# A change to a kernel

A Trainium2 kernel in raw Bass. Each change is traced through the code before it is run; then its result is given, and at the end why.

## The inputs

From the reference program:

~~~python
kernel_name = 'mk_conv_attn_hybrid_d2_conv_nhwc256_r2_bd814d'
~~~

The reference program's inputs, by name, type and shape:

~~~text
x: float32 [4, 32, 32, 128]
L0_conv_Wq: float32 [128, 128]
L0_conv_Wk: float32 [128, 128]
L0_conv_Wv: float32 [128, 128]
L0_conv_w_lr: float32 [128]
L0_conv_w_forget: float32 [128]
L0_conv_w_eta: float32 [128]
L0_conv_w1_0: float32 [128, 256]
L0_conv_w2_0: float32 [256, 128]
L0_conv_w1_1: float32 [128, 256]
L0_conv_w2_1: float32 [256, 128]
L1_attn_Wt: float32 [128, 32]
L1_attn_Wx: float32 [128, 32]
L1_attn_bh: float32 [32]
L1_attn_Wa: float32 [32, 1]
L1_attn_ba: float32 [1]
L1_ffn_Wr: float32 [128, 8]
L1_ffn_br: float32 [8]
L1_ffn_ln_g: float32 [8, 128]
L1_ffn_ln_b: float32 [8, 128]
L1_ffn_W1: float32 [8, 128, 512]
L1_ffn_b1: float32 [8, 512]
L1_ffn_W2: float32 [8, 512, 128]
L1_ffn_b2: float32 [8, 128]
~~~

## The kernel

This version passes the check below. Parts that the changes do not touch are left out, as marked.

~~~python
from contextlib import ExitStack
import concourse.bass as bass
from concourse import mybir
F32 = mybir.dt.float32
BF16 = mybir.dt.bfloat16
ALU = mybir.AluOpType
ACT = mybir.ActivationFunctionType
AX = mybir.AxisListType
B, T, C, D = 4, 32, 32, 128
S = T * C
NT = B * S // 128
DE = 256
NC_E = DE // 128
U = 32
WIN = 32
# ... lines 16 to 20 left out
C_ID, C_MEAN, C_GRP, C_BAND, C_EDGE, C_RANK, C_SEL = 0, 128, 256, 384, 544, 800, 808
C_ALL = C_SEL + 512
PARAMS = ("21", "11", "10", "20")
def prepare(nc, st, sb, inp, consts):
    sem = lambda name: st.enter_context(nc.semaphore(name))
# ... lines 26 to 28 left out
    with ExitStack() as ctx:
        xs = ctx.enter_context(nc.sbuf_tensor("xs", [128, T, 128], F32))
        xf = sb["vs"][:, :, :].rearrange("p t (b c) -> p t b c", b=B)
        xg = ctx.enter_context(nc.sbuf_tensor("xg", [128, T, B, C], F32))
        proj = ctx.enter_context(nc.sbuf_tensor("proj", [128, T, NP], F32))
        wcat = ctx.enter_context(nc.sbuf_tensor("wcat", [128, NP], F32))
        bst = ctx.enter_context(nc.sbuf_tensor("bst", [128, B, 2, 6], F32))
        mv = ctx.enter_context(nc.sbuf_tensor("mv", [128, B, 2], F32))
        me = ctx.enter_context(nc.sbuf_tensor("me", [128, B, 2], F32))
        ge = ctx.enter_context(nc.sbuf_tensor("ge", [128, B, 2], F32))
        gvar = ctx.enter_context(nc.sbuf_tensor("gvar", [128, B], F32))
        gsd = ctx.enter_context(nc.sbuf_tensor("gsd", [128, B], F32))
        grs = ctx.enter_context(nc.sbuf_tensor("grs", [128, B], F32))
        gneg = ctx.enter_context(nc.sbuf_tensor("gneg", [128, B], F32))
        ss = ctx.enter_context(nc.sbuf_tensor("ss", [128, T, 2], F32))
        sn = ctx.enter_context(nc.sbuf_tensor("sn", [128, T, 2], F32))
        sig = ctx.enter_context(nc.sbuf_tensor("sig", [128, 3, T], F32))
        ps = [ctx.enter_context(nc.psum_tensor(f"pp{i}", [128, 512], F32)) for i in range(8)]
# ... lines 47 to 57 left out
        with nc.Block() as block:
            @block.sync
            def _(sp):
                xv = inp["x"].rearrange("b t c d -> b c t d")
                for b in range(B):
                    sp.dma_start(xs[32 * b:32 * b + 32, :, :], xv[b]).then_inc(load_x, 16)
                sp.dma_start(sb["cst"][:, :], consts).then_inc(load_c, 16)
                sp.dma_start(sb["x1"][:, :, :], inp["x"].rearrange("b t c d -> (b t c) d").rearrange("(n p) d -> p n d", p=128)).then_inc(sb["load_xb"], 16)
            @block.scalar
            def _(act):
# ... lines 68 to 76 left out
                for g in range(T // 4):
                    act.wait_ge(xt_done, g + 1)
                    nc.scalar.copy(xf[:, 4 * g:4 * g + 4, :, :].rearrange("p t b c -> p (t b c)"), ps[g % 4][:, :]).then_inc(xf_ready, 1)
# ... lines 80 to 84 left out
                def k_turned(g):
                    act.wait_ge(qk_turned, 2 * g + 2)
                    nc.scalar.copy(sb["kf"][:, 4 * g:4 * g + 4, :].rearrange("p t n -> p (t n)"), ps[6 + g % 2][:, :]).then_inc(qk_ready, 1)
                for t in range(T):
                    act.wait_ge(proj_done, t + 1)
                    nc.scalar.copy(proj[:, t, :], ps[t % 4][:, 0:NP]).then_inc(proj_ready, 1)
# ... lines 91 to 102 left out
                for h in range(2):
                    act.wait_ge(dot_done, h + 1)
                    nc.scalar.mul(sb["kdot"][:, 16 * h:16 * h + 16, :].rearrange("p t c -> p (t c)"), ps[h][:, :], float(C))
                act.wait_ge(load_p, 16 * 4)
            @block.tensor
            def _(pe):
                cst = sb["cst"]
                ident = cst[:, C_ID:C_ID + 128]
                pe.wait_ge(load_c, 16)
                pe.wait_ge(load_x, 64)
                for t in range(T):
                    if t % 4 == 0 and t >= 16:
                        pe.wait_ge(xf_ready, t // 4 - 3)
                    i = nc.tensor.transpose(ps[(t // 4) % 4][:, 128 * (t % 4):128 * (t % 4) + 128], xs[:, t, :], ident)
# ... lines 117 to 120 left out
                nc.tensor.matmul(ps[7][:, 0:2 * B], cst[:, C_GRP:C_GRP + 128],
# ... lines 122 to 124 left out
                for t in range(T):
                    if t >= 4:
                        pe.wait_ge(proj_ready, t - 3)
                    nc.tensor.matmul(ps[t % 4][:, 0:NP], xg[:, t, :, :].rearrange("p b c -> p (b c)"), wcat[:, :],
                                     start=True, stop=True).then_inc(proj_done, 1)
                pe.wait_ge(sig_ready, 1)
                for b in range(B):
                    nc.tensor.matmul(ps[3][:, 64 * b:64 * b + 64], cst[:, C_SEL + 128 * b:C_SEL + 128 * b + 128],
                                     sig[:, 1:3, :].rearrange("p g t -> p (g t)"), start=True, stop=True)
                nc.tensor.matmul(ps[3][:, 256:256 + T], cst[:, C_MEAN:C_MEAN + 128], sig[:, 0, :],
                                 start=True, stop=True).then_inc(gate_done, 1)
                def dots(g):
                    pe.wait_ge(qk_ready, min(g + 2, T // 4))
                    pe.wait_ge(k_pad, 1)
                    for t in range(4 * g, 4 * g + 4):
                        for b in range(B):
                            m = nc.tensor.matmul(ps[t // 16][32 * b:32 * b + 32, 32 * (t % 16):32 * (t % 16) + 32],
# ... lines 142 to 144 left out
                for g in range(T // 4):
# ... lines 146 to 148 left out
                    for j in range(2):
                        if g >= 2:
                            pe.wait_ge(q_copied, g - 1)
                        for i in range(4):
                            t = 4 * g + i
                            src = proj[:, t, 0:128] if j == 0 else sb["ktok"][:, t, :]
                            m = nc.tensor.transpose(ps[4 + 2 * j + g % 2][:, 128 * i:128 * i + 128], src, ident)
# ... lines 156 to 160 left out
            def _(pool):
# ... lines 162 to 167 left out
                nc.gpsimd.tensor_tensor(sb["vs"][:, T // 2:T, :], proj[:, T // 2:T, 256:384], sb["coef"][:, T // 2:T, 8:9].to_broadcast([128, T // 2, 128]), ALU.mult)
            @block.vector
            def _(dve):
# ... lines 171 to 183 left out
                for b in range(B):
                    i = nc.vector.scalar_tensor_tensor(out=me[:, b, 1:2], in0=mv[:, b, 0:1], scalar=mv[:, b, 0:1],
                                                       in1=mv[:, b, 1:2], op0=ALU.mult, op1=ALU.add)
                i.then_inc(gn_chain, 1)
                dve.wait_ge(gn_sum, 1)
                nc.vector.tensor_copy(ge[:, :, :].rearrange("p b s -> p (b s)"), ps[7][:, 0:2 * B]).then_inc(gn_chain, 1)
                dve.wait_ge(gn_chain, 4)
                for b in range(B):
                    i = nc.vector.tensor_scalar(gvar[:, b:b + 1], ge[:, b, 0:1], ge[:, b, 0:1], -1.0, ALU.mult, ALU.mult)
# ... lines 193 to 199 left out
                nc.vector.scalar_tensor_tensor(out=gneg[:, :], in0=ge[:, :, 0], scalar=-1.0, in1=grs[:, :],
                                               op0=ALU.mult, op1=ALU.mult).then_inc(gn_step, 1)
                dve.wait_ge(gn_step, 3)
                for b in range(B):
                    nc.vector.tensor_scalar(xg[:, :, b, :], xf[:, :, b, :], grs[:, b:b + 1], gneg[:, b:b + 1],
                                            ALU.mult, ALU.add).then_inc(xg_ready, 1)
                for c in range(NCK):
# ... lines 207 to 214 left out
                    nc.vector.tensor_tensor(proj[:, st_, 0:128], proj[:, st_, 0:128], sn[:, st_, 0:1].to_broadcast([128, CH, 128]), ALU.mult)
                    nc.vector.tensor_tensor(sb["ktok"][:, st_, :], proj[:, st_, 128:256], sn[:, st_, 1:2].to_broadcast([128, CH, 128]), ALU.mult).then_inc(qk_normed, 1)
                dve.wait_ge(gate_done, 1)
                gates = ps[3][:, 0:256].rearrange("p (b g t) -> p b g t", b=B, g=2)
                for b in range(B):
                    nc.vector.tensor_copy(sb["coef"][:, :, b], gates[:, b, 1, :])
                    nc.vector.tensor_scalar(sb["coef"][:, :, 4 + b], gates[:, b, 0, :], -1.0, 1.0, ALU.mult, ALU.add)
                nc.vector.tensor_scalar(sb["coef"][:, :, 8], ps[3][:, 256:256 + T], -MAX_LR * 2.0 / (C * D), None, ALU.mult).then_inc(coef_ready, 1)
                dve.wait_ge(coef_ready, 1)
                dve.wait_ge(v_less, NCK)
                nc.vector.tensor_tensor(sb["vs"][:, 0:T // 2, :], proj[:, 0:T // 2, 256:384], sb["coef"][:, 0:T // 2, 8:9].to_broadcast([128, T // 2, 128]), ALU.mult)
                for g in range(T // 4):
                    dve.wait_ge(qk_turned, 2 * g + 1)
                    nc.vector.tensor_copy(sb["qf"][:, :, 4 * g:4 * g + 4, :].rearrange("p b t c -> p t b c"),
                                          ps[4 + g % 2][:, :].rearrange("p (t b c) -> p t b c", t=4, b=B)).then_inc(q_copied, 1)
def learn(nc, st, sb):
    sem = lambda name: st.enter_context(nc.semaphore(name))
    with ExitStack() as ctx:
        def buf(name, shape):
            return ctx.enter_context(nc.sbuf_tensor("l_" + name, shape, F32))
# ... lines 235 to 246 left out
        def bank(name, n=1):
            return ctx.enter_context(nc.psum_tensor("lp_" + name, [128, 512 * n], F32))
# ... lines 249 to 277 left out
        def rotated(engine, forward, backward):
# ... lines 279 to 282 left out
            backward(T - 1, last=True)
            forward(T - 1, steps=False)
        with nc.Block() as block:
            @block.gpsimd
            def _(pool):
                def per_batch(x, n):
                    return x[:, :].rearrange("p (b a) -> p b a", a=1).to_broadcast([128, B, n])
# ... lines 290 to 293 left out
                def keep_of(t, k):
                    for h in range(2):
                        pool.wait_ge(w_ready[k], t * 2 + h + 1)
                        nc.gpsimd.tensor_tensor(KW[k][:, half(h), :], W[k][:, half(h), :],
                                                keep[:, half(h)].rearrange("p (b a) -> p b a", a=1).to_broadcast([128, 2, 256]),
                                                ALU.mult).then_inc(kept[k], 1)
                def scaled(dst, gate):
                    return nc.gpsimd.tensor_tensor(dst[:, :].rearrange("p (b c) -> p b c", b=B),
                                                   kx[:, :].rearrange("p (b c) -> p b c", b=B), per_batch(gate, C), ALU.mult)
                def forward(p, grads=True, steps=True):
# ... lines 304 to 307 left out
                    if steps:
# ... lines 309 to 313 left out
                        nc.gpsimd.tensor_tensor(sk[:, :].rearrange("p (b c) -> p b c", b=B), sb["kdot"][:, bass.ds(t, 1), :].to_broadcast([128, B, C]),
                                                sb["cst"][:, C_MEAN:C_MEAN + 128].rearrange("p (b c) -> p b c", b=B), ALU.mult).then_inc(sk_ready, 1)
# ... lines 316 to 334 left out
                def backward(t, last=False):
# ... lines 336 to 345 left out
            def _(act):
# ... lines 347 to 357 left out
                def feature(t, n, dst, width, scale=None):
                    act.wait_ge(turned, t * 6 + n)
                    if scale is None:
                        nc.scalar.copy(dst[:, :], ps_t[:, 0:width]).then_inc(gf_ready, 1)
                    else:
                        nc.scalar.mul(dst[:, :], ps_t[:, 0:width], scale).then_inc(gf_ready, 1)
                def wt(t, n, k, h):
                    act.wait_ge(wt_done, t * 6 + n)
                    nc.scalar.copy(flat(WT[k][:, half(h), :]), wt_bank(k, h)).then_inc(wt_ready, 1)
# ... lines 367 to 388 left out
                def backward(t, last=False):
# ... lines 390 to 404 left out
                for k in ("20", "21"):
                    for b in range(B):
                        i = nc.scalar.copy(W[k][:, b, :], sb["first" + k][:, :])
# ... lines 408 to 411 left out
            def _(dve):
                def momentum(t, k, n, batches):
# ... lines 414 to 416 left out
                    for b in batches:
                        i = nc.vector.scalar_tensor_tensor(out=M[k][:, b, :], in0=M[k][:, b, :], scalar=eta[:, b:b + 1],
                                                           in1=ps_g[b][:, 0:256], op0=ALU.mult, op1=ALU.add)
                        if b % 2:
                            i.then_inc(mom_ready, 1)
                def update(t, k, n):
                    dve.wait_ge(keep_in, t + 1)
                    for b in range(B):
                        dve.wait_ge(mom_ready, mom(t, n, b // 2))
                        i = nc.vector.scalar_tensor_tensor(out=W[k][:, b, :], in0=W[k][:, b, :], scalar=keep[:, b:b + 1],
                                                           in1=M[k][:, b, :], op0=ALU.mult, op1=ALU.add)
                        if b % 2:
                            i.then_inc(w_ready[k], 1)
                def slope_in(t, l, p):
                    dve.wait_ge(sq_ready, t * 2 + l + 1)
                    nc.vector.scalar_tensor_tensor(out=u[l][:, :], in0=q[l][:, :], scalar=1.0, in1=p[:, 0:256],
                                                   op0=ALU.add, op1=ALU.mult)
                    nc.vector.scalar_tensor_tensor(out=dd[l][:, :], in0=q[l][:, :], scalar=1.0 / 3.0, in1=p[:, 0:256],
                                                   op0=ALU.add, op1=ALU.mult).then_inc(u_ready[l], 1)
                def slope_out(t, l, p):
                    dve.wait_ge(tanh_ready[l], t * 2 + 2)
                    dve.wait_ge(u_ready[l], t + 1)
                    nc.vector.scalar_tensor_tensor(out=v[l][:, :], in0=p[:, 0:256], scalar=-1.0, in1=dd[l][:, :],
                                                   op0=ALU.add, op1=ALU.mult).then_inc(slope_ready[l], 1)
                    dve.wait_ge(slope_ready[l], t * 2 + 1)
                    nc.vector.scalar_tensor_tensor(out=gp[l][:, :], in0=v[l][:, :], scalar=-3.0 * GELU_C, in1=p[:, 256:512],
                                                   op0=ALU.mult, op1=ALU.add).then_inc(slope_ready[l], 1)
                def slope_times(t, l, p, n):
                    dve.wait_ge(slope_ready[l], t * 2 + 2)
                    dve.wait_ge(mm_done, t * 7 + n)
                    nc.vector.scalar_tensor_tensor(out=da[l][:, :], in0=gp[l][:, :], scalar=1.0, in1=p[:, 0:256],
                                                   op0=ALU.add, op1=ALU.mult).then_inc(chain, 1)
                def forward(p, grads=True, steps=True):
# ... lines 450 to 453 left out
                    if steps:
# ... lines 455 to 458 left out
                        nc.vector.scalar_tensor_tensor(out=hv[:, :], in0=ps_h[:, 0:128], scalar=lr, in1=step_of(t, "vs"),
                                                       op0=ALU.mult, op1=ALU.add).then_inc(chain, 1)
# ... lines 461 to 467 left out
                def backward(t, last=False):
                    dve.wait_ge(mm_done, t * 7 + Y)
                    dve.wait_ge(chain, t * 6 + K_HV)
                    nc.vector.scalar_tensor_tensor(out=dp[:, :], in0=ps_h[:, 0:128], scalar=lr, in1=hv[:, :],
                                                   op0=ALU.mult, op1=ALU.add).then_inc(chain, 1)
# ... lines 473 to 488 left out
            def _(pe):
                ident = sb["cst"][:, C_ID:C_ID + 128]
# ... lines 491 to 501 left out
                def turn(x, width):
                    for h in range(width // 128):
                        i = nc.tensor.transpose(ps_t[:, 128 * h:128 * h + 128], x[:, 128 * h:128 * h + 128], ident)
                    i.then_inc(turned, 1)
                def turn_w(k, h):
                    for j in range(4):
                        i = nc.tensor.transpose(wt_bank(k, h)[:, 128 * j:128 * j + 128],
                                                W[k][:, 2 * h + j // 2, 128 * (j % 2):128 * (j % 2) + 128], ident)
# ... lines 510 to 556 left out
                def backward(t, last=False):
# ... lines 558 to 582 left out
                    if not last:
# ... lines 584 to 588 left out
                    if not last:
# ... lines 590 to 594 left out
def read_out(nc, st, sb, inp):
    sem = lambda name: st.enter_context(nc.semaphore(name))
    with ExitStack() as ctx:
        def buf(name, shape):
            return ctx.enter_context(nc.sbuf_tensor("r_" + name, shape, F32))
# ... lines 600 to 604 left out
        ps_a0, ps_a1 = (ctx.enter_context(nc.psum_tensor("rp_a" + n, [128, 1024], F32)) for n in "01")
        ps_h, ps_z, ps_x = (ctx.enter_context(nc.psum_tensor("rp_" + n, [128, 512], F32)) for n in "hzx")
# ... lines 607 to 614 left out
        with nc.Block() as block:
# ... lines 616 to 630 left out
            def _(pe):
                ident = sb["cst"][:, C_ID:C_ID + 128]
                for k in range(N + 4):
# ... lines 634 to 653 left out
                        pe.wait_ge(wf_ready, 3)
                        pe.wait_ge(h_ready, n + 1)
                        if n >= 1:
                            pe.wait_ge(g1_ready, n)
                        for h in range(2):
                            i = nc.tensor.matmul(ps_a1[:, 512 * h:512 * h + 512], wf["11"][:, 128 * h:128 * h + 128], h1[n % 4][:, :],
                                                 start=True, stop=True)
                        i.then_inc(a1_done, 1)
                    if 3 <= k <= N + 2:
                        n = k - 3
                        pe.wait_ge(wf_ready, 4)
                        pe.wait_ge(g1_ready, n + 1)
                        if n >= 1:
                            pe.wait_ge(z_ready, n)
                        for h in range(2):
                            i = nc.tensor.matmul(ps_z[:, :], wf["21"][:, 128 * h:128 * h + 128], g1[n % 2][:, 512 * h:512 * h + 512],
                                                 start=h == 0, stop=h == 1)
                        i.then_inc(z_done, 1)
                    if 4 <= k:
                        n = k - 4
                        pe.wait_ge(z_ready, n + 1)
                        if n >= 1:
                            pe.wait_ge(x1_ready, n)
                        for i in range(4):
                            m = nc.tensor.transpose(ps_x[:, 128 * i:128 * i + 128], z[n % 2][:, 128 * i:128 * i + 128], ident)
                        m.then_inc(x_done, 1)
            @block.vector
            def _(dve):
                for i, k in enumerate(order):
                    w = wf[k]
                    nc.vector.tensor_reduce(w[:, :], sb["w" + k][:, :, :].rearrange("p b n -> p n b"), AX.X, ALU.add).then_inc(wf_sum, 1)
                    dve.wait_ge(wf_sum, i + 1)
                    nc.vector.tensor_scalar(w[:, :], w[:, :], 1.0 / B, None, ALU.mult).then_inc(wf_ready, 1)
                for k in range(1, N + 5):
                    if k <= N:
                        n = k - 1
                        dve.wait_ge(h_done, n + 1)
                        if n >= 4:
                            dve.wait_ge(a1_done, n - 3)
                            dve.wait_ge(z_ready, n - 3)
                        nc.vector.tensor_tensor(h1[n % 4][:, :], ps_h[:, :], q(n), ALU.add).then_inc(h_ready, 1)
                    if 3 <= k <= N + 2:
                        n = k - 3
                        dve.wait_ge(z_done, n + 1)
                        dve.wait_ge(h_ready, n + 1)
                        if n >= 2:
                            dve.wait_ge(x_done, n - 1)
                        nc.vector.tensor_tensor(z[n % 2][:, :], ps_z[:, :], h1[n % 4][:, :], ALU.add).then_inc(z_ready, 1)
                    if 4 <= k <= N + 3:
                        n = k - 4
                        dve.wait_ge(x_done, n + 1)
                        dve.wait_ge(sb["load_xb"], 16)
                        x1 = sb["x1"][:, 4 * n:4 * n + 4, :].rearrange("p t f -> p (t f)")
                        nc.vector.tensor_tensor(x1, ps_x[:, :], x1, ALU.add).then_inc(x1_ready, 1)
                    if 5 <= k:
                        n = k - 5
                        dve.wait_ge(x1_ready, n + 1)
                        for i in range(4):
                            m = nc.vector.bn_stats(bst[:, 4 * n + i, :], sb["x1"][:, 4 * n + i, :])
                        m.then_inc(st_ready, 1)
                        dve.wait_ge(st_ready, n + 1)
                        for i in range(4):
                            m = nc.vector.bn_aggr(sb["mv"][:, 4 * n + i, :], bst[:, 4 * n + i, :])
                        m.then_inc(mv_ready, 1)
def attend(nc, st, sb, inp):
    sem = lambda name: st.enter_context(nc.semaphore(name))
    HALF = WIN // 2
    QL, QN = WIN - 1, (WIN - 1) + S + WIN
    R = 8
    GR = WIN // 4
    SPAN = S + WIN
    NTB = S // 128
    with ExitStack() as ctx:
        def buf(name, shape):
# ... lines 728 to 734 stand in the diff
        hs = [buf(f"h{i}", [128, SPAN]) for i in range(R)]
        wag = buf("wag", [128, GR, 32])
# ... lines 737 to 749 stand in the diff
        ve, std_ready, rstd_ready, xl_ready = sem("t_ve"), sem("t_std"), sem("t_rstd"), sem("t_xl")
        xl_turned, xlf_ready = sem("t_turn"), sem("t_xlf")
        qk_done, qk_ready = sem("t_qk"), sem("t_qkr")
        sum_ready = [sem("t_sumv"), sem("t_sump")]
        tanh_ready, e_done = sem("t_tanh"), sem("t_edone")
        soft, exp_ready = sem("t_soft"), sem("t_exp")
        am_ready, at_done, at_ready, v_done = sem("t_am"), sem("t_at"), sem("t_atr"), sem("t_v")
# ... lines 757 to 762 stand in the diff
        def on_pool(i):
            return i % 3 == 2
        def nth(i):
            return sum(on_pool(k) == on_pool(i) for k in range(i + 1))
        def add(ns, eng, i):
            if i >= R:
                eng.wait_ge(e_done, (i - R) // 4 + 1)
            s0, t0 = starts(order[i])
            nc_out = hs[i % R][:, :].rearrange("p (g i) -> p g i", i=WIN)
            qv = qp[:, QL + t0:QL + t0 + SPAN].rearrange("p (g i) -> p g i", i=WIN)
            k0 = HALF + s0
            kv = kp[:, k0:k0 + SPAN - WIN + 1:WIN].rearrange("p (g a) -> p g a", a=1).to_broadcast([128, SPAN // WIN, WIN])
            ns.tensor_tensor(nc_out, qv, kv, ALU.add).then_inc(sum_ready[on_pool(i)], 1)
        with nc.Block() as block:
            @block.sync
            def _(sp):
                sp.dma_start(wt[:, :], inp["L1_attn_Wt"]).then_inc(load, 16)
                sp.dma_start(wx[:, :], inp["L1_attn_Wx"]).then_inc(load, 16)
                for b in range(B):
                    sp.dma_start(bh[32 * b:32 * b + 32, :], inp["L1_attn_bh"].rearrange("(u a) -> u a", a=1)).then_inc(load, 16)
                sp.dma_start(ba[:, :], inp["L1_attn_ba"].partition_broadcast(128)).then_inc(load, 16)
                sp.wait_ge(wa_clear, 1)
                for b in range(B):
                    sp.dma_start(wa[32 * b:32 * b + 32, b:b + 1], inp["L1_attn_Wa"]).then_inc(load_wa, 16)
                sp.wait_ge(cleared, 2)
# ... lines 788 to 800 stand in the diff
                pool.wait_ge(wa_clear, 2)
                for r in range(GR):
                    m = nc.gpsimd.tensor_copy(wag[:, r, B * r:B * r + B], wa[:, :])
                m.then_inc(wag_ready, 1)
                pool.wait_ge(qk_ready, 2)
                for i in range(WIN):
                    if on_pool(i):
                        add(nc.gpsimd, pool, i)
            @block.scalar
            def _(act):
                act.wait_ge(ve, 1)
                nc.scalar.activation(std[:, :], std[:, :], ACT.Sqrt).then_inc(std_ready, 1)
                for g in range(NT // 4):
                    act.wait_ge(xl_turned, g + 1)
                    nc.scalar.copy(xlf[:, 512 * g:512 * g + 512], ps[g % 2][:, :]).then_inc(xlf_ready, 1)
                act.wait_ge(cleared, 4)
                act.wait_ge(load, 16 * 7)
                for h in range(2):
                    act.wait_ge(qk_done, 2 * h + 1)
                    nc.scalar.activation(qp[:, QL + 512 * h:QL + 512 * h + 512], ps[2 + h][:, :], ACT.Identity, bias=bh[:, 0:1])
                    act.wait_ge(qk_done, 2 * h + 2)
                    nc.scalar.copy(kp[:, HALF + 512 * h:HALF + 512 * h + 512], ps[4 + h][:, :]).then_inc(qk_ready, 1)
                for i in range(WIN):
                    act.wait_ge(sum_ready[on_pool(i)], nth(i))
                    t0 = -starts(order[i])[1]
                    nc.scalar.activation(hs[i % R][:, t0:t0 + S], hs[i % R][:, t0:t0 + S], ACT.Tanh).then_inc(tanh_ready, 1)
                act.wait_ge(e_done, GR)
                for h in range(2):
                    nc.scalar.copy(es[:, 512 * h:512 * h + 512], ps_e[:, 512 * h:512 * h + 512]).then_inc(es_ready, 1)
                act.wait_ge(soft, 3)
                nc.scalar.activation(e[:, :, :, :], e[:, :, :, :], ACT.Exp).then_inc(exp_ready, 1)
                for n in range(NTB):
                    act.wait_ge(at_done, n + 1)
# ... lines 834 to 840 stand in the diff
                for g in range(NT // 4):
                    pe.wait_ge(xl_ready, 4 * g + 4)
                    if g >= 2:
                        pe.wait_ge(xlf_ready, g - 1)
                    for i in range(4):
                        m = nc.tensor.transpose(ps[g % 2][:, 128 * i:128 * i + 128], xl[:, 4 * g + i, :], ident)
                    m.then_inc(xl_turned, 1)
                pe.wait_ge(load, 16 * 7)
                pe.wait_ge(xlf_ready, NT // 4)
                for h in range(2):
                    for w, o in ((wt, 2), (wx, 4)):
                        for b in range(B):
                            m = nc.tensor.matmul(ps[o + h][32 * b:32 * b + 32, :], w[:, :], xlf[:, 1024 * b + 512 * h:1024 * b + 512 * h + 512],
                                                 start=True, stop=True)
                        m.then_inc(qk_done, 1)
                pe.wait_ge(wag_ready, 1)
                for r in range(GR):
                    pe.wait_ge(tanh_ready, 4 * r + 4)
                    for h in range(2):
                        for g in range(4):
                            i = 4 * r + g
                            t0 = -starts(order[i])[1] + 512 * h
                            m = nc.tensor.matmul(ps_e[32 * g:32 * g + 32, 512 * h:512 * h + 512], wag[:, r, :],
                                                 hs[i % R][:, t0:t0 + 512], start=r == 0, stop=r == GR - 1)
                    m.then_inc(e_done, 1)
                pe.wait_ge(es_ready, 2)
# ... lines 867 to 873 stand in the diff
                        n = k
                        pe.wait_ge(am_ready, n + 1)
                        if n >= 2:
# ... lines 877 to 895 stand in the diff
                mv = sb["mv"]
                nc.vector.tensor_scalar(std[:, :], mv[:, :, 1], 1e-5, None, ALU.add).then_inc(ve, 1)
                dve.wait_ge(std_ready, 1)
                nc.vector.reciprocal(rstd[:, :], std[:, :]).then_inc(rstd_ready, 1)
                dve.wait_ge(rstd_ready, 1)
                for n in range(NT):
                    nc.vector.tensor_scalar(xl[:, n, :], sb["x1"][:, n, :], mv[:, n, 0:1], rstd[:, n:n + 1],
                                            ALU.subtract, ALU.mult).then_inc(xl_ready, 1)
                dve.wait_ge(qk_ready, 2)
                for i in range(WIN):
                    if not on_pool(i):
                        add(nc.vector, dve, i)
                dve.wait_ge(et_done, 1)
                edge = sb["cst"][:, C_EDGE:C_EDGE + NTB * WIN].rearrange("p (n j) -> p n j", j=WIN)
                pe_ = ps_e[:, :].rearrange("p (n j b) -> p n b j", n=NTB, b=B)
                for b in range(B):
                    m = nc.vector.scalar_tensor_tensor(out=e[:, :, b, :], in0=pe_[:, :, b, :], scalar=ba[:, 0:1], in1=edge,
                                                       op0=ALU.add, op1=ALU.add)
                m.then_inc(soft, 1)
                dve.wait_ge(soft, 1)
                er = e[:, :, :, :].rearrange("p n b j -> p (n b) j")
                bc = mx[:, :].rearrange("p (n a) -> p n a", a=1).to_broadcast([128, NTB * B, WIN])
                nc.vector.tensor_reduce(mx[:, :], er, AX.X, ALU.max).then_inc(soft, 1)
                dve.wait_ge(soft, 2)
                nc.vector.tensor_tensor(er, er, bc, ALU.subtract).then_inc(soft, 1)
                dve.wait_ge(exp_ready, 1)
                nc.vector.tensor_reduce(mx[:, :], er, AX.X, ALU.add).then_inc(soft, 1)
                dve.wait_ge(soft, 4)
                nc.vector.reciprocal(mx[:, :], mx[:, :]).then_inc(soft, 1)
# ... lines 925 to 944 stand in the diff
                        dve.wait_ge(x2_ready, n + 1)
                        for b in range(B):
                            m = nc.vector.bn_stats(bst[:, NTB * b + n, :], sb["x1"][:, NTB * b + n, :])
                        m.then_inc(st_ready, 1)
                        dve.wait_ge(st_ready, n + 1)
                        for b in range(B):
                            m = nc.vector.bn_aggr(mv[:, NTB * b + n, :], bst[:, NTB * b + n, :])
                        m.then_inc(mv_ready, 1)
                dve.wait_ge(mv_ready, NTB)
def experts(nc, st, sb, inp, out):
    sem = lambda name: st.enter_context(nc.semaphore(name))
    NH = H // 128
    with ExitStack() as ctx:
        def buf(name, shape, dt=F32):
            return ctx.enter_context(nc.sbuf_tensor("f_" + name, shape, dt))
        def split(name, shape):
            return [buf(name + part, shape, BF16) for part in ("_hi", "_lo")]
        std, r1, v2, s2, r12 = (buf(n, [128, NT]) for n in ("std", "r1", "v2", "s2", "r12"))
        xn = buf("xn", [128, 8, 128])
        xnf = buf("xnf", [128, NT * 128])
        wr, br = buf("wr", [128, E]), buf("br", [128, E])
        lg, key, sel, ex, lg2 = (buf(n, [128, NT, E]) for n in ("lg", "key", "sel", "ex", "lg2"))
        m1, mk = buf("m1", [128, NT]), buf("mk", [128, NT])
        wt8 = buf("wt8", [E, NT * 128])
        b2 = buf("b2", [E, 128])
        NROW = 2 * E + E * NH
        HB = NT * E
        rowp, colp = buf("rowp", [NROW, 128]), buf("colp", [128, NROW])
        lng, lnb, b1t = colp[:, 0:E], colp[:, E:2 * E], colp[:, 2 * E:NROW].rearrange("p (e h) -> p e h", h=NH)
        w1 = [buf(f"w1{i}", [128, H]) for i in range(2)]
        w1g = [buf(f"w1g{i}", [128, H]) for i in range(2)]
        w1s, w2s = [split(f"w1s{i}", [128, H]) for i in range(2)], [split(f"w2s{i}", [128, NH, 128]) for i in range(2)]
        xs = split("xs", [128, NT * 128])
        hs = [split(f"hs{i}", [128, NH, 512]) for i in range(2)]
        w2 = [buf(f"w2{i}", [128, NH, 128]) for i in range(2)]
        hb = [buf(f"hb{i}", [128, NH]) for i in range(2)]
        hh = [buf(f"hh{i}", [128, NH, 512]) for i in range(2)]
        PRODUCTS = ((0, 0), (0, 1), (1, 0))
        ps_h = [ctx.enter_context(nc.psum_tensor(f"fp_h{i}", [128, 512], F32)) for i in range(4)]
        ps_y = [ctx.enter_context(nc.psum_tensor(f"fp_y{i}", [128, 512], F32)) for i in range(2)]
        ps_r, ps_b = (ctx.enter_context(nc.psum_tensor("fp_" + n, [128, 512], F32)) for n in "rb")
        x_hi, x_lo, w_hi, w_lo, h_hi, h_lo = (sem("f_" + n) for n in ("xhi", "xlo", "whi", "wlo", "hhi", "hlo"))
        load, load_w, stored = sem("f_load"), [sem("f_lw0"), sem("f_lw1")], sem("f_out")
        nrm, sq1 = sem("f_nrm"), sem("f_sq")
        xn_ready, xn_turned, xnf_ready = sem("f_xn"), sem("f_turn"), sem("f_xnf")
        lg_done, rt, ex_ready = sem("f_lg"), sem("f_rt"), sem("f_ex")
        shares = sem("f_shares")
        wt_done, wt_ready, bt_done, bt_used = sem("f_wt"), sem("f_wtr"), sem("f_bt"), sem("f_btu")
        w_ready, hb_done, hb_ready = sem("f_w"), sem("f_hbd"), sem("f_hb")
        h_done, h_ready, y_done, y_used = sem("f_h"), sem("f_hr"), sem("f_y"), sem("f_yu")
        h_lo_first = sem("f_hlo0")
        col_done, col_ready = sem("f_cold"), sem("f_col")
        NCH = S * B // 512
        NN = E * NCH
        def split_done(engine, n):
            if n == 0:
                engine.wait_ge(h_lo_first, 2)
            else:
                engine.wait_ge(h_lo, 2 * n)
        with nc.Block() as block:
            @block.sync
            def _(sp):
                sp.dma_start(wr[:, :], inp["L1_ffn_Wr"]).then_inc(load, 16)
                sp.dma_start(br[:, :], inp["L1_ffn_br"].partition_broadcast(128)).then_inc(load, 16)
                sp.dma_start(b2[:, :], inp["L1_ffn_b2"]).then_inc(load, 16)
                sp.dma_start(rowp[0:E, :], inp["L1_ffn_ln_g"]).then_inc(load, 16)
                sp.dma_start(rowp[E:2 * E, :], inp["L1_ffn_ln_b"]).then_inc(load, 16)
                sp.dma_start(rowp[2 * E:NROW, :], inp["L1_ffn_b1"].rearrange("e (h p) -> (e h) p", p=128)).then_inc(load, 16)
                for e in range(E):
                    if e >= 2:
                        sp.wait_ge(w_lo, 2 * (e - 1))
                        sp.wait_ge(hb_done, e - 1)
                    sp.dma_start(w1[e % 2][:, :], inp["L1_ffn_W1"][e]).then_inc(load_w[e % 2], 16)
                    sp.dma_start(w2[e % 2][:, :, :], inp["L1_ffn_W2"][e].rearrange("(h p) d -> p h d", p=128)).then_inc(load_w[e % 2], 16)
                ov = out.rearrange("b t c d -> (b t c) d").rearrange("(n p) d -> p n d", p=128)
                for n in range(NCH):
                    sp.wait_ge(y_used, 4 * (NN - NCH + n + 1))
                    sp.dma_start(ov[:, 4 * n:4 * n + 4, :], sb["x1"][:, 4 * n:4 * n + 4, :]).then_inc(stored, 16)
                sp.wait_ge(stored, 16 * NCH)
            @block.scalar
            def _(act):
# ... lines 1026 to 1029 left out
                for g in range(NT // 4):
                    act.wait_ge(xn_turned, g + 1)
                    nc.scalar.copy(xnf[:, 512 * g:512 * g + 512], ps_y[g % 2][:, :]).then_inc(xnf_ready, 1)
                    act.wait_ge(xnf_ready, g + 1)
                    nc.scalar.copy(xs[0][:, 512 * g:512 * g + 512], xnf[:, 512 * g:512 * g + 512]).then_inc(x_hi, 1)
                for n in range(NN):
# ... lines 1036 to 1044 left out
                    for a in range(2):
                        act.wait_ge(h_ready, NH * n + 2 * a + 2)
                        nc.scalar.copy(hs[n % 2][0][:, 2 * a:2 * a + 2, :], hh[n % 2][:, 2 * a:2 * a + 2, :]).then_inc(h_hi, 1)
# ... lines 1048 to 1050 left out
                    if 1 <= n <= NT // 4:
                        g = n - 1
                        act.wait_ge(wt_done, g + 1)
                        nc.scalar.copy(wt8[:, 512 * g:512 * g + 512], ps_r[0:E, :]).then_inc(wt_ready, 1)
# ... lines 1055 to 1073 left out
            def _(pe):
                ident = sb["cst"][:, C_ID:C_ID + 128]
                pe.wait_ge(load, 96)
                nc.tensor.transpose(ps_b[:, 0:NROW], rowp[:, :], ident[0:NROW, 0:NROW]).then_inc(col_done, 1)
                for g in range(NT // 4 + 1):
                    if g < NT // 4:
                        if g >= 2:
                            pe.wait_ge(xnf_ready, g - 1)
                        for i in range(4):
                            pe.wait_ge(xn_ready, 4 * g + i + 1)
                            m = nc.tensor.transpose(ps_y[g % 2][:, 128 * i:128 * i + 128], xn[:, 4 * (g % 2) + i, :], ident)
# ... lines 1085 to 1096 left out
                def turn_weights(g):
# ... lines 1098 to 1100 left out
                    for i in range(4):
                        m = nc.tensor.transpose(ps_r[0:E, 128 * i:128 * i + 128], sel[:, 4 * g + i, :], ident)
# ... lines 1103 to 1147 left out
            def _(dve):
                mv = sb["mv"]
                def prepare_w(e):
# ... lines 1151 to 1153 left out
                    nc.vector.tensor_scalar(w1g[e % 2][:, :], w1[e % 2][:, :], lng[:, e:e + 1], None, ALU.mult).then_inc(w_ready, 1)
# ... lines 1155 to 1161 left out
                nc.vector.tensor_tensor(v2[:, :], r1[:, :], r1[:, :], ALU.mult).then_inc(nrm, 1)
                dve.wait_ge(nrm, 3)
                nc.vector.tensor_tensor(v2[:, :], v2[:, :], mv[:, :, 1], ALU.mult).then_inc(nrm, 1)
# ... lines 1165 to 1169 left out
                nc.vector.tensor_tensor(r12[:, :], r12[:, :], r1[:, :], ALU.mult).then_inc(nrm, 1)
                dve.wait_ge(nrm, 7)
                for n in range(NT):
                    if n >= 8 and n % 4 == 0:
                        dve.wait_ge(xn_turned, (n - 8) // 4 + 1)
                    nc.vector.tensor_scalar(xn[:, n % 8, :], sb["x1"][:, n, :], mv[:, n, 0:1], r12[:, n:n + 1],
                                            ALU.subtract, ALU.mult).then_inc(xn_ready, 1)
# ... lines 1177 to 1190 left out
                def per_tile(v):
                    return v.rearrange("p (n a) -> p n a", a=1).to_broadcast([128, NT, E])
                def per_expert(v):
                    return v.rearrange("p (a e) -> p a e", a=1).to_broadcast([128, NT, E])
                rank = per_expert(sb["cst"][:, C_RANK:C_RANK + E])
                dve.wait_ge(lg_done, 1)
                link(nc.vector.tensor_tensor(lg[:, :, :], ps_r[:, 0:NT * E].rearrange("p (n e) -> p n e", e=E), per_tile(s2[:, :]), ALU.mult))
# ... lines 1198 to 1200 left out
                link(nc.vector.tensor_tensor(key[:, :, :], key[:, :, :], rank, ALU.mult))
                link(nc.vector.tensor_reduce(mk[:, :], key[:, :, :], AX.X, ALU.max))
                link(nc.vector.tensor_tensor(sel[:, :, :], key[:, :, :], per_tile(mk[:, :]), ALU.is_ge))
                link(nc.vector.scalar_tensor_tensor(out=lg2[:, :, :], in0=sel[:, :, :], scalar=-3.0e38, in1=lg[:, :, :],
                                                    op0=ALU.mult, op1=ALU.add))
                link(nc.vector.tensor_reduce(mk[:, :], lg2[:, :, :], AX.X, ALU.max))
                link(nc.vector.tensor_tensor(key[:, :, :], lg2[:, :, :], per_tile(mk[:, :]), ALU.is_ge))
                link(nc.vector.tensor_tensor(key[:, :, :], key[:, :, :], rank, ALU.mult))
# ... lines 1209 to 1213 left out
                nc.vector.tensor_tensor(ex[:, :, :], ex[:, :, :], sel[:, :, :], ALU.mult).then_inc(shares, 1)
# ... lines 1215 to 1219 left out
                nc.vector.tensor_tensor(sel[:, :, :], ex[:, :, :], per_tile(m1[:, :]), ALU.mult).then_inc(rt, 1)
                dve.wait_ge(rt, 16)
                for k in range(NN + 1):
# ... lines 1223 to 1248 left out
                    for i in range(4):
                        j = 4 * (n % NCH) + i
                        nc.vector.scalar_tensor_tensor(out=sb["x1"][:, j, :], in0=ps_y[n % 2][:, 128 * i:128 * i + 128],
                                                       scalar=sel[:, j, e:e + 1], in1=sb["x1"][:, j, :],
                                                       op0=ALU.mult, op1=ALU.add).then_inc(y_used, 1)
def build(nc, inp, consts, out):
    with ExitStack() as st:
        sb = {}
        def alloc(name, shape, dt=F32, stack=st):
            sb[name] = stack.enter_context(nc.sbuf_tensor("s_" + name, shape, dt))
        alloc("cst", [128, C_ALL])
        alloc("x1", [128, NT, 128])
        alloc("mv", [128, NT, 2])
        sb["load_xb"] = st.enter_context(nc.semaphore("load_xb"))
        mem = st.enter_context(ExitStack())
# ... lines 1264 to 1267 left out
        steps = mem.enter_context(ExitStack())
# ... lines 1269 to 1284 left out
def shape_constants():
# ... lines 1286 to 1291 left out
    w = np.arange(128 + WIN)
    c[:, C_BAND:C_BAND + 128 + WIN] = (w[None] >= p[:, None]) & (w[None] < p[:, None] + WIN)
    for n in range(S // 128):
        for j in range(WIN):
            key = 128 * n - WIN // 2 + p + (j - p) % WIN
            c[:, C_EDGE + WIN * n + j] = np.where((key < 0) | (key >= S), -10000.0, 0.0)
# ... lines 1298 to 1319 left out
~~~

## The check

Each version is built for the chip and then run in the instruction-level simulator with its race detector on. The run must end, and the outputs must be finite and agree with the reference within bounds. A version can fail by a data race, a semaphore race, a deadlock, NaN or inf, wrong values, a read of memory that it has not written, or a refusal by the build. The simulator fills memory that was never written with NaN and refuses most reads of bytes that still belong to an earlier tile. The race detector takes semaphore waits and drains, with what follows from them, as order. Queue order serves between TensorE's matmuls and transposes, except in the row-tile case below; on another engine it does not order a compute instruction's write after an earlier compute instruction's read, whatever the distance. It also counts as data races, when nothing orders them, two engines on one PSUM bank and 32-partition quadrant, reads included; two matmuls from different row tiles of one tiling mode into one bank and quadrant; and two Pool instructions in which different Q7 cores both read or both write the same 16 partitions, the cores being counted from each operand's start partition. A wait on an engine's compute instruction covers its earlier compute instructions. Most reads of SBUF or PSUM bytes last written under another tensor's name are refused, padding included.

## Change 1, to the kernel above

~~~diff
--- before.py
+++ after.py
@@ -728,7 +728,8 @@
             return ctx.enter_context(nc.sbuf_tensor("t_" + name, shape, F32))
         xl = buf("xl", [128, NT, 128])
         xlf = buf("xlf", [128, NT * 128])
-        xsh = buf("xsh", [128, B, NTB + 1, 128])
+        xsh = buf("xsh", [128, B, NTB, 128])
+        xtail = buf("xtail", [128, NTB, 128])
         wt, wx = buf("wt", [128, U]), buf("wx", [128, U])
         wa, bh, ba = buf("wa", [128, B]), buf("bh", [128, 1]), buf("ba", [128, 1])
         qp, kp = buf("qp", [128, QN]), buf("kp", [128, SPAN])
@@ -737,13 +738,16 @@
         es = buf("es", [128, S])
         e = buf("e", [128, NTB, B, WIN])
         mx = buf("mx", [128, NTB * B])
-        am = [buf(f"am{i}", [128, B, 160]) for i in range(2)]
+        am = [buf(f"am{i}", [128, B, 128]) for i in range(2)]
+        tails = [buf(f"tail{i}", [128, 128]) for i in range(2)]
         at1 = [buf(f"at1{i}", [128, 512]) for i in range(2)]
-        at2 = [buf(f"at2{i}", [32, 512]) for i in range(2)]
+        at2 = [buf(f"at2{i}", [128, 128]) for i in range(2)]
         std, rstd = buf("std", [128, NT]), buf("rstd", [128, NT])
         bst = buf("bst", [128, NT, 6])
-        ps = [ctx.enter_context(nc.psum_tensor(f"tp{i}", [128, 512], F32)) for i in range(6)]
-        ps_e = ctx.enter_context(nc.psum_tensor("tp_e", [128, 1024], F32))
+        ps_v = ctx.enter_context(nc.psum_tensor("tp_v", [128, 4 * 512], F32))
+        ps = [ctx.enter_context(nc.psum_tensor(f"tp{i}", [128, 512], F32))[:, :] for i in range(4)]
+        ps += [ps_v[:, 0:512], ps_v[:, 512:1024]]
+        ps_e = ps_v[:, 1024:2048]
         load, load_wa, shifted = sem("t_load"), sem("t_loadwa"), sem("t_shift")
         cleared, wa_clear, wag_ready = sem("t_cleared"), sem("t_waclear"), sem("t_wag")
         es_ready, et_done = sem("t_es"), sem("t_et")
@@ -757,6 +761,8 @@
         x2_ready, st_ready, mv_ready = sem("t_x2"), sem("t_st"), sem("t_mv")
         places = [GR * (i % 4) + i // 4 for i in range(WIN)]
         order = [(p + HALF) % WIN for p in places]
+        def value(b, n):
+            return ps_v[:, 512 * b + 128 * (n % 2):512 * b + 128 * (n % 2) + 128]
         def starts(j):
             s0 = j if j < HALF else j - WIN
             return s0, s0 - (HALF - 1)
@@ -788,13 +794,15 @@
                 for b in range(B):
                     sp.wait_ge(xl_ready, 8 * b + 8)
                     sp.dma_start(xsh[HALF:128, b, 0:NTB, :], xl[0:128 - HALF, 8 * b:8 * b + 8, :]).then_inc(shifted, 16)
-                    sp.dma_start(xsh[0:HALF, b, 1:NTB + 1, :], xl[128 - HALF:128, 8 * b:8 * b + 8, :]).then_inc(shifted, 16)
+                    sp.dma_start(xsh[0:HALF, b, 1:NTB, :], xl[128 - HALF:128, 8 * b:8 * b + 7, :]).then_inc(shifted, 16)
+                    sp.dma_start(xtail[32 * b:32 * b + HALF, :, :], xl[128 - HALF:128, 8 * b:8 * b + 8, :]).then_inc(shifted, 16)
+                    sp.dma_start(xtail[32 * b + HALF:32 * b + 32, 0:NTB - 1, :], xl[0:HALF, 8 * b + 1:8 * b + 8, :]).then_inc(shifted, 16)
             @block.gpsimd
             def _(pool):
                 nc.gpsimd.memset(wa[:, :], 0.0).then_inc(wa_clear, 1)
                 nc.gpsimd.memset(wag[:, :, :], 0.0).then_inc(wa_clear, 1)
                 nc.gpsimd.memset(xsh[:, :, 0, :], 0.0).then_inc(cleared, 1)
-                nc.gpsimd.memset(xsh[:, :, NTB, :], 0.0).then_inc(cleared, 1)
+                nc.gpsimd.memset(xtail[:, NTB - 1, :], 0.0).then_inc(cleared, 1)
                 nc.gpsimd.memset(qp[:, :], 0.0).then_inc(cleared, 1)
                 nc.gpsimd.memset(kp[:, :], 0.0).then_inc(cleared, 1)
                 pool.wait_ge(load_wa, 16 * B)
@@ -834,7 +842,7 @@
                     if n >= 2:
                         act.wait_ge(v_done, n - 1)
                     nc.scalar.copy(at1[n % 2][:, :], ps[n % 2][:, :])
-                    nc.scalar.copy(at2[n % 2][:, :], ps[2 + n % 2][0:32, :]).then_inc(at_ready, 1)
+                    nc.scalar.copy(at2[n % 2][:, :], ps[2 + n % 2][:, 0:128]).then_inc(at_ready, 1)
             @block.tensor
             def _(pe):
                 ident = sb["cst"][:, C_ID:C_ID + 128]
@@ -867,7 +875,7 @@
                 for n in range(NTB):
                     m = nc.tensor.transpose(ps_e[:, 128 * n:128 * n + 128], es[:, 128 * n:128 * n + 128], ident)
                 m.then_inc(et_done, 1)
-                pe.wait_ge(shifted, 16 * 2 * B)
+                pe.wait_ge(shifted, 16 * 4 * B)
                 pe.wait_ge(qk_ready, 2)
                 for k in range(NTB + 1):
                     if k < NTB:
@@ -877,19 +885,17 @@
                             pe.wait_ge(at_ready, n - 1)
                         for b in range(B):
                             nc.tensor.transpose(ps[n % 2][:, 128 * b:128 * b + 128], am[n % 2][:, b, 0:128], ident)
-                        for b in range(B):
-                            m = nc.tensor.transpose(ps[2 + n % 2][0:32, 128 * b:128 * b + 128], am[n % 2][:, b, 128:160], ident)
-                        m.then_inc(at_done, 1)
+                        nc.tensor.transpose(ps[2 + n % 2][:, 0:128], tails[n % 2][:, :], ident).then_inc(at_done, 1)
                     if k >= 1:
                         n = k - 1
                         pe.wait_ge(at_ready, n + 1)
                         if n >= 2:
                             pe.wait_ge(x2_ready, n - 1)
                         for b in range(B):
-                            nc.tensor.matmul(ps[4 + n % 2][:, 128 * b:128 * b + 128], at1[n % 2][:, 128 * b:128 * b + 128],
-                                             xsh[:, b, n, :], start=True, stop=False)
-                            m = nc.tensor.matmul(ps[4 + n % 2][:, 128 * b:128 * b + 128], at2[n % 2][:, 128 * b:128 * b + 128],
-                                                 xsh[0:32, b, n + 1, :], start=False, stop=True)
+                            nc.tensor.matmul(value(b, n), at1[n % 2][:, 128 * b:128 * b + 128], xsh[:, b, n, :], start=True, stop=False)
+                        for b in range(B):
+                            m = nc.tensor.matmul(value(b, n), at2[n % 2][32 * b:32 * b + 32, :], xtail[32 * b:32 * b + 32, n, :],
+                                                 start=False, stop=True)
                         m.then_inc(v_done, 1)
             @block.vector
             def _(dve):
@@ -925,20 +931,22 @@
                 dve.wait_ge(soft, 5)
                 nc.vector.tensor_tensor(er, er, bc, ALU.mult).then_inc(soft, 1)
                 dve.wait_ge(soft, 6)
-                band = sb["cst"][:, C_BAND:C_BAND + 160].rearrange("p (r j) -> p r j", j=WIN)
+                band = sb["cst"][:, C_BAND:C_BAND + 128].rearrange("p (r j) -> p r j", j=WIN)
+                last = sb["cst"][:, C_BAND + 128:C_BAND + 160].rearrange("p (a j) -> p a j", a=1)
                 x1v = sb["x1"][:, :, :].rearrange("p (b n) f -> p b n f", b=B)
                 for k in range(NTB + 3):
                     if k < NTB:
                         if k >= 2:
                             dve.wait_ge(at_done, k - 1)
                         for b in range(B):
-                            m = nc.vector.tensor_tensor(am[k % 2][:, b, :].rearrange("p (r j) -> p r j", j=WIN),
-                                                        e[:, k, b:b + 1, :].to_broadcast([128, 5, WIN]), band, ALU.mult)
-                        m.then_inc(am_ready, 1)
+                            nc.vector.tensor_tensor(am[k % 2][:, b, :].rearrange("p (r j) -> p r j", j=WIN),
+                                                    e[:, k, b:b + 1, :].to_broadcast([128, 4, WIN]), band, ALU.mult)
+                        nc.vector.tensor_tensor(tails[k % 2][:, :].rearrange("p (b j) -> p b j", b=B), e[:, k, :, :],
+                                                last.to_broadcast([128, B, WIN]), ALU.mult).then_inc(am_ready, 1)
                     if 2 <= k < NTB + 2:
                         n = k - 2
                         dve.wait_ge(v_done, n + 1)
-                        nc.vector.tensor_tensor(x1v[:, :, n, :], ps[4 + n % 2][:, :].rearrange("p (b f) -> p b f", b=B),
+                        nc.vector.tensor_tensor(x1v[:, :, n, :], ps_v[:, :].rearrange("p (b c) -> p b c", b=B)[:, :, 128 * (n % 2):128 * (n % 2) + 128],
                                                 x1v[:, :, n, :], ALU.add).then_inc(x2_ready, 1)
                     if k >= 3:
                         n = k - 3
~~~

### Trace

1. Hunks in order.
- `xsh` loses slot NTB and `xtail` [128, 8, 128] is new.
- `am` narrows to 128 columns. `tails` [128,128] x2 is new. `at2` becomes [128,128].
- PSUM: `ps_v` covers four banks. `ps[4]`, `ps[5]` are its banks 0 and 1, and `ps_e` is its banks 2 and 3. `ps[0..3]` stay single banks.
- `value(b, n)`: bank b of `ps_v`, columns 128*(n%2).
- sync: four shift DMAs per b instead of two. Pool: the second memset now targets `xtail`.
- scalar: `at2` copy is now 128 partitions by 128 columns.
- tensor: the `shifted` wait is 16*4*B, there is one tail transpose, and the K=128 matmuls are followed by four K=32 matmuls.
- vector: `am` has four groups, a `tails` product is added, and the x1 add reads across four banks.

2. Space. SBUF per partition: `xsh` 18432 to 16384, `xtail` +4096, `am` -1024, `tails` +1024, `at2` 4096 to 1024. The net change is -1024 bytes. PSUM was 6 + 2 banks and is now 4 + 4, so 8 of 8. It fits.

3. Who fills `xtail`? With NTB = 8, `xtail[32b:32b+16, 0:8]` comes from `xl[112:128]` of tiles 8b..8b+7. `xtail[32b+16:32b+32, 0:7]` comes from `xl[0:16]` of tiles 8b+1..8b+7. The remaining slot 7, rows 16..31 of each group, comes from the memset of `xtail[:, NTB - 1, :]`. That memset also covers rows 0..15, which a DMA then overwrites. The printed `sp.wait_ge(cleared, 2)` stands before the DMAs. The first two `cleared` increments are the `xsh` and `xtail` memsets, both on Pool, so the overwrite is ordered. All bytes are written.

4. `xsh` slot 0, rows 0..15: memset. Slots 1..7, rows 0..15: DMA from tiles 8b..8b+6, seven against seven. Rows 16..127 are filled by the first DMA for slots 0..7. The matmul reads `xsh[:, b, n, :]` with n at most 7, which is inside.

5. Counts. DMAs per b are 4, times B = 4 gives 16 DMAs and 256 in total. The wait is `16 * 4 * B` = 256. It is the full sum, so no partial completion can meet it, and `cleared` still totals 4.

6. Values of the tail. `tails[:, 32b+j] = e[:, k, b, j] * last[j]`, where `last` is band columns 128..159, formerly group 4. Transposed, row 32b+j holds it for all 128 queries. The matmul takes `at2[32b:32b+32, :]` against `xtail[32b:32b+32, n, :]`. Rows 0..15 are the end of tile n and rows 16..31 the start of tile n+1, which is what `xsh[0:32, b, n+1, :]` held. Both operands start at 0/32/64/96, the row tile starts that the Trainium skill's TensorE page lists. The arithmetic is right.

7. Accumulation bits. The four start=True matmuls run first, then four start=False ones. Would one start clear another's bits? The PSUM page says the clear covers the bank written, and each b has its own bank. Bank b holds only its own group between start and stop. The next n's start clears bits of the finished half, not its data. The sum survives.

8. Row tiles. The K=32 matmuls are at four different row tiles but go to four different banks, b to bank b in every trip. The K=128 one is another tiling mode. No two row tiles of one mode share a bank.

9. Aliasing of `ps[4]`, `ps[5]`, `ps_e`. At n = 0 the values go to banks 0..3 of `ps_v`. Banks 0 and 1 were read by scalar for `kp`, and `pe.wait_ge(qk_ready, 2)` covers that. Banks 2 and 3 were read by vector in the `e` additions. These precede `soft` 1, which vector waits for before any `am` product, and PE waits `am_ready`. Closed for the first trip.

10. `tails` and `at2` reuse. Vector at k >= 2 waits `at_done` k-1, and the tail transpose carries `at_done` after the `am` transposes. Scalar at n >= 2 waits `v_done` n-1, posted by the last K=32 matmul. One `am_ready` per k, on the last product, covers the earlier ones. These close, and no cycle appears: PE at n waits `x2_ready` n-1, which vector posts at k = n, while PE's k = n+1 transposes need only `am` n+1.

11. Now vector's read against PE's next write. Vector reads value n at its k = n+2, after `v_done` n+1, with `ps_v[...][:, :, 128*(n%2):...]`, that is all four banks. PE writes value n+1 into the same four banks, other columns. Formerly parity chose between `ps[4]` and `ps[5]`. What orders read 0 before matmuls 1? PE at n = 1 passes `if n >= 2` without an `x2_ready` wait. Its other waits are `at_ready` 2 and, for the transposes just before, `am_ready` 3.

12. Does `am_ready` 3 imply read 0? Vector at k = 2 writes `am` 2 and posts `am_ready` 3, then waits `v_done` 1 and does the read. The increment precedes the read, so it implies nothing about it. `at_ready` 2 comes from scalar after `at_done` 2, from `am_ready` 2, which is earlier still.

13. And the other way: read 0 waits `v_done` 1 only, not 2. So read 0 (banks 0..3, all partitions) and matmuls 1 (banks 0..3) are unordered. Middle trip, n = 4: PE waits `x2_ready` 3, i.e. reads 0..2, so read 3 is free against matmuls 4. Last, n = 7: `x2_ready` 6 gives reads 0..5, and read 6 is free against matmuls 7. The columns differ, but the PSUM page says a different address in the same bank and quadrant still collides.

14. Remaining: the x1 add has one PSUM input and one SBUF input, legal. `at2` copy reads `ps[2 + n % 2][:, 0:128]`, all written by the tail transpose, and parity still separates those banks.

15. Weighing: data, counts, initialisation and space all hold. The double buffer moved from two banks into two halves of one bank while the wait stayed at two trips behind. No printed chain orders the vector read n with matmuls n+1, for seven trips. The forecast is a PSUM bank race between TensorE and VectorE, met first at read 0 and matmuls 1.

Verdict before the run: it fails with a data race (chance of passing: 4 in 100).

### Result

The version failed with a data race.

~~~text
PsumBankConflict: PSUM bank conflict (core 0): DVE READ(tp_v) and the earlier PE WRITE(tp_v) both use PSUM bank 0, partitions 0-31, and nothing orders them: the earlier instruction is PE instruction #3761 and engine DVE is only synchronized with PE instructions through #3755.
Prior Instruction I-2366 :  PE Matmult wait:S[t_atr]>=2 out=[dt.float32@tp_v_set+128:[[2048, 128], [1, 128]]] in=[dt.float32@t_xsh_set+128:[[4096, 128], [1, 128]], dt.float32@t_at11_set:[[512, 128], [1, 128]]] start_tensor_calc=True stop_tensor_calc=False tile_size=(128, 128) tile_position=(0, 0) 
Current Instruction I-2579 : DVE TensorTensor wait:S[t_v]>=1 out=[dt.float32@s_x1_set:[[4096, 128], [1024, 4], [1, 128]]] in=[dt.float32@tp_v_set:[[2048, 128], [512, 4], [1, 128]], dt.float32@s_x1_set:[[4096, 128], [1024, 4], [1, 128]]] op=AluOpType.add  update:S[t_x2]++1
~~~

## Trying a fix

Step 13 found it: the `S[t_v]>=1` read of `tp_v` covers PE only through #3755, while #3761, the `tp_v+128` matmul of n = 1, waits only `S[t_atr]>=2`. PE must await the preceding read; a vector-side wait would leave matmul-after-read unordered.

~~~diff
--- before.py
+++ after.py
@@ -890,6 +890,6 @@
                         n = k - 1
                         pe.wait_ge(at_ready, n + 1)
-                        if n >= 2:
-                            pe.wait_ge(x2_ready, n - 1)
+                        if n >= 1:
+                            pe.wait_ge(x2_ready, n)
                         for b in range(B):
                             nc.tensor.matmul(value(b, n), at1[n % 2][:, 128 * b:128 * b + 128], xsh[:, b, n, :], start=True, stop=False)
~~~

Matmuls n now follow reads 0 to n-1, and read n still follows `v_done` n+1, so reads and writes of the four banks alternate. The new risk is a cycle: vector's trip n+1 posts `am_ready` n+2 before read n-1, which needs only `v_done` n from PE's preceding trip, so none arises. A hidden fault in the K=32 accumulation across tiling modes is the main remaining doubt. Chance of passing: 90 in 100.

The patched version passed the check.

The run confirms the wait for reads 0 to n-1 and that the K=32 accumulation is accepted; the patched version was not run on a chip. The patch cures the fault. Matmuls n+1 no longer overlap read n, so the two halves buy no such overlap. "a vector-side wait would leave matmul-after-read unordered" is false: with `dve.wait_ge(v_done, min(n + 2, NTB))`, matmuls n+1 come before read n, and matmuls n+2 still await read n through the unpatched `x2_ready`. So "PE must await the preceding read" is too strict as well: the patch is one way to order the pair, the vector-side wait is another, and that one was not run.

## Why change 1 failed

The deciding rule is in the PSUM page of the Trainium skill and in the message: a TensorE write and a VectorE read conflict by bank and quadrant, not by address. In the kernel before, the two-behind wait was enough because `ps[4 + n % 2]` gave consecutive tiles separate banks. That page measured `PSUM_COLLISION` with wrong reads on trn2 when such accesses overlap, so on a chip the overlap could raise that error and give wrong values; this kernel was not run on one.

The trace in hindsight. The forecast was right, and by the real cause. Steps 11 to 13 decided it, and the message names the pair that step 13 found. The recount holds: n = 4 leaves read 3 free, n = 7 leaves read 6 free, seven pairs in all; SBUF changes by -1024 bytes and the `shifted` total is 256. The patched version keeps the `xtail` loads, the split matmul loops, the K=32 row tiles and both halves of each bank, so the simulator accepts what steps 3 to 8 describe; it settles nothing about the chip.

To carry over. When a double buffer moves from two PSUM banks to two column ranges of one bank, recount the waits: where both ranges lie in the same quadrants, each trip's read must be ordered against the next trip's writes. The writer may wait for that read, or the reader may wait for those writes while the writer keeps its older wait.
